# Extra TensorE work to hold the matmul clock: widened router matmuls, and filler matmuls through the attention pipeline and at the start of the expert phase

A Trainium2 kernel in raw Bass, reviewed for correctness before it was run.

## The reference

~~~python
import numpy as np
import jax
import jax.numpy as jnp
def _softmax(x, axis=-1):
    return jax.nn.softmax(x, axis=axis)
def _gelu(x):
    return jax.nn.gelu(x, approximate=True)
def _silu(x):
    return jax.nn.silu(x)
def _sigmoid(x):
    return jax.nn.sigmoid(x)
def _layernorm(x, axis=-1, eps=1e-05):
    m = jnp.mean(x, axis=axis, keepdims=True)
    v = jnp.var(x, axis=axis, keepdims=True)
    return (x - m) / jnp.sqrt(v + eps)
def _scatter_add(tgt, idx, src, axis=0):
    return tgt.at[idx].add(src)
def _segment_sum(src, seg, n):
    return jax.ops.segment_sum(src, seg, n)
kernel_name = 'mk_seq_preln_d1_jaxref_r8_724a04'
def setup_inputs(seed: int=0):
    np.random.seed(seed)
    _w = jnp.asarray
    def _L0_attn_setup():
        import jax, jax.numpy as jnp
        import numpy as np
        B, S, D, H = (4, 1024, 128, 16)
        HD = D // H
        def elu_feature_map(x):
            return jax.nn.elu(x) + 1.0
        key = jax.random.key(seed)
        k1, k2, k3 = jax.random.split(key, 3)
        x = jax.random.normal(k1, (B, S, D), dtype=jnp.float32)
        w_qkv = jax.random.normal(k2, (3 * D, D), dtype=jnp.float32) * D ** (-0.5)
        w_out = jax.random.normal(k3, (D, D), dtype=jnp.float32) * D ** (-0.5)
        return {'x': x, 'w_qkv': w_qkv, 'w_out': w_out}
    _L0_attn_in = _L0_attn_setup()
    def _L0_ffn_setup():
        import jax, jax.numpy as jnp
        import numpy as np
        import math
        B, S, H, I, E = (4, 256, 128, 512, 8)
        TOP_K = 2
        CAPACITY_FACTOR = 1.25
        key = jax.random.key(seed)
        k1, k2, k3, k4, k5 = jax.random.split(key, 5)
        x = jax.random.normal(k1, (B, S, H), dtype=jnp.float32)
        W_router = jax.random.normal(k2, (E, H), dtype=jnp.float32) * (1.0 / math.sqrt(H))
        b_router = jnp.zeros((E,), dtype=jnp.float32)
        experts_inter = jax.random.normal(k3, (E, H, I), dtype=jnp.float32) * 0.02
        experts_out = jax.random.normal(k4, (E, I, H), dtype=jnp.float32) * 0.02
        return {'x': x, 'W_router': W_router, 'b_router': b_router, 'experts_inter': experts_inter, 'experts_out': experts_out}
    _L0_ffn_in = _L0_ffn_setup()
    _d = {'L0_attn_x': _L0_attn_in['x'], 'L0_attn_w_qkv': _L0_attn_in['w_qkv'], 'L0_attn_w_out': _L0_attn_in['w_out'], 'L0_ffn_W_router': _L0_ffn_in['W_router'], 'L0_ffn_b_router': _L0_ffn_in['b_router'], 'L0_ffn_experts_inter': _L0_ffn_in['experts_inter'], 'L0_ffn_experts_out': _L0_ffn_in['experts_out']}
    _x0 = _d['L0_attn_x']
    _d['L0_attn_x'] = jax.random.normal(jax.random.fold_in(jax.random.key(seed), 1), (8, 1024, 128), dtype=_x0.dtype)
    del _x0
    return _d
def reference(L0_attn_x, L0_attn_w_qkv, L0_attn_w_out, L0_ffn_W_router, L0_ffn_b_router, L0_ffn_experts_inter, L0_ffn_experts_out):
    def _L0_attn_ref(x, w_qkv, w_out):
        import jax, jax.numpy as jnp
        import numpy as np
        B, S, D, H = (4, 1024, 128, 16)
        HD = D // H
        def elu_feature_map(x):
            return jax.nn.elu(x) + 1.0
        Bv, Sv, Dv = x.shape
        qkv = (x @ w_qkv.T).reshape(Bv, Sv, 3, H, HD)
        qkv = jnp.transpose(qkv, (2, 0, 3, 1, 4))
        q, k, v = (qkv[0], qkv[1], qkv[2])
        q = elu_feature_map(q)
        k = elu_feature_map(k)
        kv = jnp.einsum('bhsd,bhse->bhde', k, v)
        out = jnp.einsum('bhsd,bhde->bhse', q, kv)
        k_sum = k.sum(axis=2)
        normalizer = jnp.einsum('bhsd,bhd->bhs', q, k_sum)[..., None]
        normalizer = jnp.maximum(normalizer, 1e-06)
        out = (out / normalizer).transpose(0, 2, 1, 3).reshape(Bv, Sv, Dv)
        return out @ w_out.T
    def _L0_ffn_ref(x, W_router, b_router, experts_inter, experts_out):
        import jax, jax.numpy as jnp
        import numpy as np
        import math
        B, S, H, I, E = (4, 256, 128, 512, 8)
        TOP_K = 2
        CAPACITY_FACTOR = 1.25
        b, s, h = x.shape
        e = experts_inter.shape[0]
        T = b * s
        capacity = math.ceil(T / e * CAPACITY_FACTOR)
        x_flat = x.reshape(T, h)
        logits = x_flat @ W_router.T + b_router
        weights_flat = jax.nn.softmax(logits, axis=-1)
        top_vals, top_idx = jax.lax.top_k(weights_flat, TOP_K)
        topk_flat = jnp.zeros_like(weights_flat).at[jnp.arange(T)[:, None], top_idx].set(top_vals)
        routing_mask = (topk_flat > 0).astype(jnp.int32)
        order = jnp.argsort(-routing_mask, axis=0, stable=True)
        sorted_mask = jnp.take_along_axis(routing_mask, order, axis=0)
        sorted_mask = sorted_mask[:capacity]
        sorted_idx = order[:capacity]
        used_tokens = (sorted_idx * sorted_mask).reshape(-1)
        mask_flat = sorted_mask.reshape(-1).astype(x.dtype)
        inputs_tokens = x_flat[used_tokens] * mask_flat[:, None]
        inputs_tokens = inputs_tokens.reshape(capacity, e, h)
        inputs_weights = jnp.take_along_axis(topk_flat, sorted_idx, axis=0)
        hmid = jnp.einsum('ceh,ehi->cei', inputs_tokens, experts_inter)
        hmid = jax.nn.relu(hmid)
        out = jnp.einsum('cei,eih->ceh', hmid, experts_out)
        out = out * inputs_weights[:, :, None]
        combined = jnp.zeros((T, h), dtype=x.dtype).at[used_tokens].add(out.reshape(-1, h))
        return combined.reshape(b, s, h)
    x = L0_attn_x
    x = x + _L0_attn_ref(_layernorm(x, axis=-1), L0_attn_w_qkv, L0_attn_w_out)
    x = x + _L0_ffn_ref(_layernorm(x, axis=-1), L0_ffn_W_router, L0_ffn_b_router, L0_ffn_experts_inter, L0_ffn_experts_out)
    return x
_drawn_inputs = setup_inputs
def setup_inputs(seed=0):
    import zlib
    import numpy as np
    out = dict(_drawn_inputs(seed))
    spreads = {'L0_ffn_b_router': (0.0, 0.8)}
    factors = {'L0_ffn_experts_inter': 2.682}
    for name, (base, spread) in spreads.items():
        noise = np.random.default_rng([zlib.crc32(name.encode()), seed]).standard_normal(out[name].shape)
        drawn = base * np.exp(spread * noise) if base else spread * noise
        out[name] = jnp.asarray(drawn.astype(out[name].dtype))
    for name, factor in factors.items():
        out[name] = (out[name] * factor).astype(out[name].dtype)
    return out
~~~

## The kernel before

This version passed the check below.

Parts that the change does not touch are left out, as marked.

~~~python
from contextlib import ExitStack
import concourse.bass as bass
from concourse import mybir
F32 = mybir.dt.float32
F32R = mybir.dt.float32r
BF16 = mybir.dt.bfloat16
I32 = mybir.dt.int32
U32 = mybir.dt.uint32
ALU = mybir.AluOpType
ACT = mybir.ActivationFunctionType
AX = mybir.AxisListType
P = 128
HEADS = 16
TOP = 2
LN_EPS = 1e-5
NORM_MIN = 1e-6
ON_QUEUE = 16
HEAD_WARM = (14, 8)
FAR = 16384.0
class Seq:
    def __init__(self, n, parity, half):
        self.n, self.u, self.half = n, parity, half
    @staticmethod
    def fixed(n):
        return Seq(n, n % 2, n // 2)
    def shift(self, k):
        if isinstance(self.n, int):
            return Seq.fixed(self.n + k)
        v = self.u + k
        return Seq(self.n + k, v % 2, self.half + v // 2)
def wait(eng, sem, value, most=None):
    if isinstance(value, int):
        if most is not None:
            value = min(value, most)
        if value <= 0:
            return
    eng.wait_ge(sem, value)
class Chain:
    def __init__(self, eng, sem, per, first=0):
        self.eng, self.sem, self.per, self.first = eng, sem, per, first
    def begin(self, b):
        self.base, self.j = (b.n - self.first) * self.per, 0
    def tick(self, ins):
        self.j += 1
        assert self.j <= self.per
        ins.then_inc(self.sem, 1)
        return self.j
    def after(self, j):
        self.eng.wait_ge(self.sem, self.base + j)
    def link(self, ins):
        self.after(self.tick(ins))
    def end(self):
        assert self.j == self.per, (self.j, self.per)
def moe_layer(nc, x, w_qkv, w_out, w_router, b_router, w_inter, w_exp_out, out):
    NB, S, D = x.shape
    E, _, I = w_inter.shape
    TILES = S // P
    CH = 2
    TC = TILES // CH
    HD = D // HEADS
    CAP = -(-NB * S * 5 // (E * 4))
    ET = CAP // P
    PAIR = 2
    NCH = ET // PAIR
    IB = I // P
    PAY = D + 2 * E
    ROWS = NB * S * TOP
    ON = D + HEADS
    AHEAD = 2
    CHUNKS = E * NCH
    KEPT = 16
    EARLY = 4
    assert D == P and CAP % P == 0 and ET % PAIR == 0 and TC * P == 512
    x_v = x.rearrange("b (p t) d -> b p t d", p=P)
    out_v = out.rearrange("b (p t) d -> b p t d", p=P)
    shares = nc.dram_tensor("shares", [ROWS, D], F32).ap()
    shares_v = shares.rearrange("(b p t) d -> b p (t d)", b=NB, p=P)
    places = nc.dram_tensor("places", [E * CAP, PAY], F32).ap()
    blank_v = places.rearrange("(e p t) c -> e p (t c)", e=E, p=P)
    places_v = places.rearrange("(e m p t) c -> e m p (t c)", e=E, m=NCH, p=P)
    w2_v = w_exp_out.rearrange("e (c p) h -> e p c h", p=P)
    with ExitStack() as ctx:
        def sb(name, shape, dt=F32):
            return ctx.enter_context(nc.sbuf_tensor(name, shape, dt))
        def sem(name):
            return ctx.enter_context(nc.semaphore(name))
        bank = [ctx.enter_context(nc.psum_tensor(f"bank{i}", [P, 512], F32)) for i in range(8)]
        ident = sb("ident", [P, P])
        ident_bf = sb("ident_bf", [P, P], BF16)
        before = sb("before", [P, P], BF16)
        ones_bf = sb("ones_bf", [P, P], BF16)
        head_mask = sb("head_mask", [P, HEADS, HD])
        head_sel = sb("head_sel", [P, HEADS])
        number_e = sb("number_e", [P, TILES, E])
        base_e = sb("base_e", [P, TILES, E])
        bias_e = sb("bias_e", [P, E])
        w_t = sb("w_t", [P, 4, P])
        wr_t = sb("wr_t", [P, E])
        minus_one = sb("minus_one", [P, 1])
        pair_id = sb("pair_id", [P, NB, TILES])
        xs = sb("xs", [P, NB, TILES, PAY])
        stats = sb("stats", [P, AHEAD + NB, 2 * TILES, 6])
        ln = sb("ln", [P, 2, 10, 2 * TILES])
        g_sb = sb("g_sb", [P, D + 1])
        gt_sb = sb("gt_sb", [P, D])
        kvn = sb("kvn", [P, ON])
        nrm = sb("nrm", [P, CH, TC * HEADS])
        rnrm = sb("rnrm", [P, CH, TC * HEADS])
        logit = sb("logit", [P, TILES, E])
        top_val = sb("top_val", [P, TILES, 8])
        top_idx = sb("top_idx", [P, TILES, 8], U32)
        expo = sb("expo", [P, TILES, E])
        total = sb("total", [P, 3, TILES])
        chosen = sb("chosen", [P, TOP, TILES, E])
        either = sb("either", [P, TILES, E])
        taken = sb("taken", [P, E])
        base_m = sb("base_m", [P, TILES, E])
        over = sb("over", [P, TILES, E])
        place = sb("place", [P, TILES, E])
        place_k = sb("place_k", [P, TOP, TILES, E])
        mask_bf = sb("mask_bf", [P, TILES, E], BF16)
        seen = sb("seen", [P, NB + 1, E], BF16)
        choice = sb("choice", [P, TOP, TILES])
        spot = sb("spot", [P, NB, TOP, TILES], I32)
        limit = sb("limit", [P, NCH])
        needs = sb("needs", [P, NCH, E], I32)
        ends = sb("ends", [P, NB - 1], I32)
        rows = sb("rows", [P, E, PAIR, PAY])
        w2 = sb("w2", [P, 2, IB, D])
        row_tokens = sb("row_tokens", [P, KEPT, PAIR], I32)
        with nc.sbuf_tensor("pair_late", [P, NB - EARLY, TILES, TOP, D], F32) as pair_late:
            pass
        w1_hl = [sb(f"w1_{h}", [P, E, I], F32R) for h in ("hi", "lo")]
        w2_hl = [sb(f"w2_{h}", [P, E, IB, D], F32R) for h in ("hi", "lo")]
        with nc.sbuf_tensor("x1t", [P, CH, 512], F32) as x1t:
            pass
        rt_hl = [sb(f"rt_{h}", [P, 2, PAIR * P], F32R) for h in ("hi", "lo")]
        with nc.sbuf_tensor("w_raw", [P, 4, P], F32) as w_raw:
            pass
        with nc.sbuf_tensor("short", [P, NCH, E, NB - 1], F32) as short, \
                nc.sbuf_tensor("late", [P, NCH, E], F32) as late, \
                nc.sbuf_tensor("not_full", [P, NB - 1, E], F32) as not_full, \
                nc.sbuf_tensor("last_chunk", [P, NB - 1, E], F32) as last_chunk, \
                nc.sbuf_tensor("last_of", [P, NB - 1], F32) as last_of:
            pass
        yt = sb("yt", [P, 2, PAIR * P])
        with nc.sbuf_tensor("w1", [P, E, I], F32) as w1:
            pass
        hid_hl = [sb(f"hid_{h}", [P, 2, IB, PAIR * P], F32R) for h in ("hi", "lo")]
        with nc.sbuf_tensor("empty", [P, ET, PAY], F32) as empty, \
                nc.sbuf_tensor("zeros", [P, TILES * TOP * D], F32) as zeros, \
                nc.sbuf_tensor("wr_raw", [E, P], F32) as wr_raw, \
                nc.sbuf_tensor("wr_raw_t", [P, E], F32) as wr_raw_t, \
                nc.sbuf_tensor("ones_f", [P, P], F32) as ones_f, \
                nc.sbuf_tensor("centre", [P, P], F32) as centre:
            pass
        yo = sb("yo", [P, KEPT, PAIR, D])
        with nc.sbuf_tensor("pair_early", [P, EARLY, TILES, TOP, D], F32) as pair_early:
# ... lines 159 to 213 left out
        pair_summed, out_ready, out_stored = sem("pair_summed"), sem("out_ready"), sem("out_stored")
        b_t0, b_t1, b_k, b_q, b_g, b_o0, b_o1, b_y = bank
        o_bank = [b_o0, b_o1]
        def k_bank(s, c):
            return b_o0 if c == 1 and isinstance(s.n, int) and s.n == 0 else b_k
# ... lines 219 to 254 left out
        def _(sp):
# ... lines 256 to 261 left out
            sp.dma_start(wr_raw[:], w_router).then_inc(w_in, ON_QUEUE)
            sp.dma_start(bias_e[:], b_router.rearrange("(a e) -> a e", a=1).to_broadcast([P, E])).then_inc(wr_in, ON_QUEUE)
            load_x(Seq.fixed(1))
            with sp.Fori(1, NB // 2) as i:
# ... lines 266 to 302 left out
        def _(pool):
# ... lines 304 to 324 left out
            g.iota(number_e[:], pattern=[[0, TILES], [1, E]], base=0, channel_multiplier=0,
                   allow_small_or_imprecise_dtypes=True).then_inc(const_done, 1)
            g.iota(base_e[:], pattern=[[0, TILES], [CAP, E]], base=int(FAR), channel_multiplier=0,
                   allow_small_or_imprecise_dtypes=True).then_inc(const_done, 1)
            g.iota(pair_id[:], pattern=[[TOP * S, NB], [TOP, TILES]], base=0, channel_multiplier=TOP * TILES,
                   allow_small_or_imprecise_dtypes=True).then_inc(payload_ids, 1)
            g.iota(limit[:], pattern=[[PAIR * P, NCH]], base=PAIR * P, channel_multiplier=0,
                   allow_small_or_imprecise_dtypes=True).then_inc(limits_set, 1)
            def arrived(b):
                pool.wait_ge(sent[b], TILES * TOP * ON_QUEUE)
# ... lines 335 to 406 left out
        def _(pe):
            mm, turn = nc.tensor.matmul, nc.tensor.transpose
            pe.wait_ge(const_done, 8)
            pe.wait_ge(w_in, 3 * ON_QUEUE)
# ... lines 411 to 413 left out
            def plus_one(b_out):
                mm(b_out[:].rearrange("p (k n) -> p k n", n=P), ones_bf[0:1, :],
                   ones_bf[0:1, :].rearrange("p (a n) -> p a n", a=1).to_broadcast([1, TC, P]), start=True, stop=False)
            def turn_x(s, c):
                pe.wait_ge(xn_ready, s.n * CH + (c + 1))
# ... lines 419 to 422 left out
            def make_k(s, c):
                pe.wait_ge(xt_ready[c], s.n + 1)
                b = k_bank(s, c)
                if b is b_k:
                    wait(pe, phik_ready, s.n * CH + c)
                plus_one(b)
                for k in range(TC):
                    ins = mm(b[:, k * P:(k + 1) * P], xt[:, c, k * P:(k + 1) * P], w_t[:, 1, :],
                             start=False, stop=(k == TC - 1))
                ins.then_inc(k_made, 1)
            def make_q(s, c):
                pe.wait_ge(xt_ready[c], s.n + 1)
                wait(pe, phiq_ready, s.n * CH + c)
                plus_one(b_q)
                mm(b_q[:], w_t[:, 0, :], xt[:, c, :], start=False, stop=True).then_inc(q_made, 1)
            def make_g(s, c):
                pe.wait_ge(phik_ready, s.n * CH + (c + 1))
                if c == 0:
                    wait(pe, kvn_ready, s.n)
                for k in range(TC):
                    ins = mm(b_g[:, 0:D + 1], phik[:, c, k * P:(k + 1) * P], xn[:, s.u, c * TC + k, :],
                             start=(c == 0 and k == 0), stop=(c == 1 and k == TC - 1))
                ins.then_inc(g_made if c else g_half, 1)
            def turn_g(s):
                pe.wait_ge(g_kept, s.n + 1)
                turn(b_g[:, GT0:GT0 + P], g_sb[:, 0:D], ident[:]).then_inc(g_turned, 1)
            def make_kv(s):
                pe.wait_ge(gt_kept, s.n + 1)
                mm(b_g[:, KV0:KV0 + P], gt_sb[:], w_t[:, 2, :], start=True, stop=True).then_inc(kv_made, 1)
            def make_o(s, c):
                if c == 0:
                    pe.wait_ge(kvn_ready, s.n + 1)
                pe.wait_ge(phiq_ready, s.n * CH + (c + 1))
                wait(pe, o_ready, s.n * CH + c)
                for k in range(TC):
                    ins = mm(o_bank[k // 2][:, (k % 2) * 256:(k % 2) * 256 + ON],
                             phiqt[:, s.u, c, k * P:(k + 1) * P], kvn[:], start=True, stop=True)
                ins.then_inc(o_made, 1)
            def turn_o(s, c):
                pe.wait_ge(o_ready, s.n * CH + (c + 1))
                wait(pe, xt_ready[c], s.n + 2, NB)
                wait(pe, x1t_ready[c], s.n)
                for k in range(TC):
                    ins = turn(b_t[c][:, k * P:(k + 1) * P], on[:, c, k * P:(k + 1) * P], ident[:])
                ins.then_inc(o_turned[c], 1)
            def make_y(s, c):
                pe.wait_ge(ot_ready[c], s.n + 1)
                if c == 0:
                    wait(pe, places_read, s.n)
                else:
                    pe.wait_ge(x1_ready, s.n * CH + 1)
                for k in range(TC):
                    ins = mm(b_y[:, k * P:(k + 1) * P], ot[:, c, k * P:(k + 1) * P], w_t[:, 3, :],
                             start=True, stop=True)
                ins.then_inc(y_made, 1)
            def turn_x1(s, c):
                pe.wait_ge(x1_ready, s.n * CH + (c + 1))
                wait(pe, ot_ready[c], s.n + 1)
                for k in range(TC):
                    ins = turn(b_t[c][:, k * P:(k + 1) * P], xs[:, s.n, c * TC + k, 0:D], ident[:])
                ins.then_inc(x1_turned[c], 1)
            def route(s, c):
                pe.wait_ge(x1t_ready[c], s.n + 1)
                if c == 0:
                    pe.wait_ge(x1_ready, s.n * CH + CH)
                    pe.wait_ge(wr_centred, 1)
                for k in range(TC):
                    j = c * TC + k
                    ins = mm(b_y[:, j * E:(j + 1) * E], x1t[:, c, k * P:(k + 1) * P], wr_t[:],
                             start=True, stop=True)
                if c == 1:
                    ins.then_inc(logits_made, 1)
            def positions(s):
                pe.wait_ge(mask_ready, s.n + 1)
                pos = b_y[:, POS0:2 * POS0].rearrange("p (t e) -> p t e", e=E)
                mm(pos, ones_bf[:], seen[:, s.n:s.n + 1, :].to_broadcast([P, TILES, E]),
                   start=True, stop=False)
                for j in range(TILES):
                    m = mask_bf[:, j:j + 1, :]
                    if j < TILES - 1:
                        mm(pos[:, j + 1:, :], ident_bf[:], m.to_broadcast([P, TILES - 1 - j, E]),
                           start=False, stop=False)
                    ins = mm(pos, before[:], m.to_broadcast([P, TILES, E]), start=False, stop=(j == TILES - 1))
                ins.then_inc(pos_made, 1)
            def centre_w1(e):
                if e == 0:
                    pe.wait_ge(w1_in, E * ON_QUEUE)
                    pe.wait_ge(centre_set, 1)
                    pe.wait_ge(phik_ready, NB * CH)
                elif e == 1:
                    pe.wait_ge(phiq_ready, NB * CH)
                wait(pe, w1_lo_ready, e - 1)
                mm(w1_bank(e)[:], centre[:], w1[:, e, :], start=True, stop=True).then_inc(w1_centred, 1)
            def count():
                pe.wait_ge(spots_ready, NB - 1)
                mm(b_g[:, 0:(NB - 1) * E], ones_bf[:], seen[:, 1:NB, :].rearrange("p b e -> p (b e)"),
                   start=True, stop=True).then_inc(counts_made, 1)
            def head():
                a, b = Seq.fixed(0), Seq.fixed(1)
                turn_x(a, 0)
                turn_x(a, 1)
                make_k(a, 0)
                make_k(a, 1)
                make_q(a, 0)
                make_g(a, 0)
                make_q(a, 1)
                make_g(a, 1)
                turn_x(b, 0)
                turn_g(a)
                turn_x(b, 1)
                make_kv(a)
                make_o(a, 0)
                make_k(b, 0)
                make_o(a, 1)
                turn_o(a, 0)
                make_y(a, 0)
                make_k(b, 1)
                turn_o(a, 1)
                make_y(a, 1)
                turn_x1(a, 0)
                make_q(b, 0)
                turn_x1(a, 1)
                route(a, 0)
                route(a, 1)
                make_g(b, 0)
                make_q(b, 1)
                make_g(b, 1)
                positions(a)
            def step(do, t):
                if t == NB + 1:
                    count()
                do(turn_g, 1)
                do(turn_x1, 2, 1, first=1)
                do(route, 2, 0, first=1)
                if t == NB + 1:
                    centre_w1(7)
                do(make_kv, 1)
                do(route, 2, 1, first=1)
                do(make_o, 1, 0)
                if t == NB:
                    centre_w1(0)
                do(turn_x, 0, 0)
                do(make_k, 0, 0)
                do(make_o, 1, 1)
                if t == NB:
                    centre_w1(1)
                do(turn_x, 0, 1)
                do(turn_o, 1, 0)
                do(positions, 2, first=1)
                if t == NB:
                    centre_w1(2)
                    centre_w1(3)
                do(make_q, 0, 0)
                do(make_k, 0, 1)
                do(make_y, 1, 0)
                do(turn_o, 1, 1)
                if t == NB:
                    centre_w1(4)
                do(make_g, 0, 0)
                do(make_y, 1, 1)
                if t == NB:
                    centre_w1(5)
                do(make_q, 0, 1)
                do(make_g, 0, 1)
                do(turn_x1, 1, 0)
                if t == NB:
                    centre_w1(6)
            for k in range(HEAD_WARM[0]):
                turn(b_o1[:, 0:P], ident[:], ident[:])
            pe.wait_ge(w_kept, 1)
            mm(b_y[:, 0:E], ones_f[:], wr_raw_t[:], start=True, stop=True).then_inc(wr_summed, 1)
            for k in range(HEAD_WARM[1]):
                turn(b_o1[:, 0:P], ident[:], ident[:])
            head()
            run(pe, step, 2, NB + 1, (NB + 2, NB + 2))
            def products(out, weights, moving):
                terms = [(w[a], x[b]) for w, x in zip(weights, moving) for a, b in ((0, 0), (0, 1), (1, 0))]
                for j, (w, x) in enumerate(terms):
                    ins = mm(out, w, x, start=(j == 0), stop=(j == len(terms) - 1))
                return ins
            def turn_rows(c):
                e, v = c % E, c % 2
                pe.wait_ge(rows_in[e], (c // E + 1) * ON_QUEUE)
                wait(pe, rt_lo_ready, c - 1)
                for k in range(PAIR):
                    ins = turn(bank[v][:, k * P:(k + 1) * P], rows[:, e, k, 0:D], ident[:])
                ins.then_inc(r_turned, 1)
            def hidden(c):
                e, v = c % E, c % 2
                if c == 0:
                    pe.wait_ge(w1_lo_ready, E)
                if c == 1:
                    pe.wait_ge(needs_set, 1)
                pe.wait_ge(rt_lo_ready, c + 1)
                for i in range(IB):
                    ins = products(bank[2 + 2 * v + i // 2][:, (i % 2) * 256:(i % 2) * 256 + PAIR * P],
                                   [[w[:, e, i * P:(i + 1) * P] for w in w1_hl]], [[r[:, v, :] for r in rt_hl]])
                    if i % 2:
                        ins.then_inc(h_made, 1)
            def expert_out(c):
                e, v = c % E, c % 2
                if c == 0:
                    pe.wait_ge(w2_lo_ready, E)
                if c == 1:
                    pe.wait_ge(places_read, NB)
                pe.wait_ge(h_lo_ready, c * 2 + 2)
                wait(pe, yo_ready, c - 1)
                products(bank[6 + v][:, 0:PAIR * P],
                         [[w[:, e, i, :] for w in w2_hl] for i in range(IB)],
                         [[h[:, v, i, :] for h in hid_hl] for i in range(IB)]).then_inc(e_made, 1)
            def turn_y(c):
                v = c % 2
                pe.wait_ge(yt_ready, c + 1)
                for k in range(PAIR):
                    ins = turn(bank[6 + v][:, 256 + k * P:256 + (k + 1) * P], yt[:, v, k * P:(k + 1) * P], ident[:])
                ins.then_inc(y_turned, 1)
            walk(turn_rows, hidden, expert_out, turn_y)
        @block.scalar
        def _(act):
            f = nc.scalar.activation
            def first_norm(s, c):
                if c == 0:
                    act.wait_ge(ln_ready, s.n + 1)
                    wait(act, g_made, s.n - 1)
                elif isinstance(s.n, int) and s.n == 0:
                    act.wait_ge(half_normed, 1)
                    act.sem_inc(xn_ready, 1)
                    return
                for j in range(c * TC, (c + 1) * TC):
                    ins = f(xn[:, s.u, j, 0:D], xs[:, s.n, j, 0:D], ACT.Identity,
                            bias=ln[:, s.u, 9, TILES + j:TILES + j + 1], scale=ln[:, s.u, 8, TILES + j:TILES + j + 1])
                ins.then_inc(xn_ready, 1)
            def keep_xt(s, c):
                act.wait_ge(x_turned[c], s.n + 1)
                wait(act, q_made, (s.n - 1) * CH + (c + 1))
                nc.scalar.copy(xt[:, c, :], b_t[c][:]).then_inc(xt_ready[c], 1)
            def exp_k(s, c):
                act.wait_ge(k_made, s.n * CH + (c + 1))
                wait(act, phik_ready, (s.n - 1) * CH + (c + 1))
                f(kx[:, c, :], k_bank(s, c)[:], ACT.Exp, bias=minus_one[:]).then_inc(k_exp, 1)
            def exp_q(s, c):
                act.wait_ge(q_made, s.n * CH + (c + 1))
                wait(act, phiq_ready, (s.n - 1) * CH + (c + 1))
                f(qx[:, c, :], b_q[:], ACT.Exp, bias=minus_one[:]).then_inc(q_exp, 1)
            def keep_g(s):
                act.wait_ge(g_made, s.n + 1)
                wait(act, kvn_ready, s.n)
                nc.scalar.copy(g_sb[:], b_g[:, 0:D + 1]).then_inc(g_kept, 1)
            def keep_gt(s):
                act.wait_ge(g_turned, s.n + 1)
                nc.scalar.copy(gt_sb[:], b_g[:, GT0:GT0 + P]).then_inc(gt_kept, 1)
            def keep_ot(s, c):
                act.wait_ge(o_turned[c], s.n + 1)
                wait(act, y_made, (s.n - 1) * CH + (c + 1))
                nc.scalar.copy(ot[:, c, :], b_t[c][:]).then_inc(ot_ready[c], 1)
            def rough_root(s):
# ... lines 679 to 682 left out
            def keep_x1t(s, c):
                act.wait_ge(x1_turned[c], s.n + 1)
                wait(act, logits_made, s.n)
                nc.scalar.copy(x1t[:, c, :], b_t[c][:]).then_inc(x1t_ready[c], 1)
            def exp_logits(s):
                wait(act, mask_ready, s.n)
# ... lines 689 to 788 left out
        def _(dve):
# ... lines 790 to 831 left out
                ch.link(v.scalar_tensor_tensor(out=r[:, 8, :], in0=r[:, 7, :], scalar=1.5, in1=r[:, 6, :],
                                               op0=ALU.add, op1=ALU.mult))
                ch.end()
                v.scalar_tensor_tensor(out=r[:, 9, :], in0=r[:, 0, :], scalar=-0.5, in1=r[:, 8, :],
                                       op0=ALU.mult, op1=ALU.mult).then_inc(ln_ready, 1)
            def phi_k(s, c):
                dve.wait_ge(k_exp, s.n * CH + (c + 1))
                wait(dve, g_made if c else g_half, s.n)
                v.scalar_tensor_tensor(out=phik[:, c, :], in0=k_bank(s, c)[:], scalar=1.0, in1=kx[:, c, :],
                                       op0=ALU.max, op1=ALU.min).then_inc(phik_ready, 1)
            def phi_q(s, c):
                dve.wait_ge(q_exp, s.n * CH + (c + 1))
                wait(dve, o_made, (s.n - 1) * CH)
                v.scalar_tensor_tensor(out=phiqt[:, s.u, c, :], in0=b_q[:], scalar=1.0, in1=qx[:, c, :],
                                       op0=ALU.max, op1=ALU.min).then_inc(phiq_ready, 1)
            def mask_kv(s):
                dve.wait_ge(kv_made, s.n + 1)
                wait(dve, o_made, s.n * CH)
                v.tensor_tensor(kvn[:, 0:D], b_g[:, KV0:KV0 + P], head_mask[:].rearrange("p h j -> p (h j)"),
                                ALU.mult)
                v.tensor_scalar(kvn[:, D:ON], head_sel[:], g_sb[:, D:D + 1], None, ALU.mult).then_inc(kvn_ready, 1)
            def normalise_o(s, c):
                dve.wait_ge(o_made, s.n * CH + (c + 1))
                wait(dve, o_turned[c], s.n)
                ch = o_links
                if c == 0:
                    ch.begin(s)
                else:
                    ch.base, ch.j = s.n * ch.per, ch.per // 2
                def heads(h):
                    return slice(h * 2 * HEADS, (h + 1) * 2 * HEADS)
                floored = [ch.tick(v.tensor_scalar(
                    nrm[:, c, heads(h)].rearrange("p (k n) -> p k n", k=2),
                    o_bank[h][:].rearrange("p (k n) -> p k n", n=256)[:, :, D:ON], NORM_MIN, None, ALU.max))
                    for h in range(2)]
                inverse = []
                for h in range(2):
                    ch.after(floored[h])
                    inverse.append(ch.tick(v.reciprocal(rnrm[:, c, heads(h)], nrm[:, c, heads(h)])))
                for h in range(2):
                    ch.after(inverse[h])
                    src = o_bank[h][:].rearrange("p (k n) -> p k n", n=256)[:, :, 0:D]
                    r = rnrm[:, c, heads(h)].rearrange("p (k h a) -> p k h a", k=2, a=1)
                    ins = v.tensor_tensor(
                        on[:, c, h * 256:(h + 1) * 256].rearrange("p (k h j) -> p k h j", k=2, j=HD),
                        src.rearrange("p k (h j) -> p k h j", j=HD), r.to_broadcast([P, 2, HEADS, HD]), ALU.mult)
                ins.then_inc(o_ready, 1)
            def residual(s, c):
                dve.wait_ge(y_made, s.n * CH + (c + 1))
                half = xs[:, s.n, c * TC:(c + 1) * TC, 0:D]
                v.tensor_tensor(half, b_y[:].rearrange("p (t d) -> p t d", d=D), half, ALU.add).then_inc(x1_ready, 1)
                dve.wait_ge(x1_ready, s.n * CH + (c + 1))
                for k in range(TC):
                    ins = v.bn_stats(stats[:, s.n + AHEAD, c * TC + k, :], half[:, k, :])
                if c == CH - 1:
                    ins.then_inc(stats2_ready, 1)
            def bcast_e(m):
                return m[:].rearrange("p (a e) -> p a e", a=1).to_broadcast([P, TILES, E])
            def wide(m):
                return m.rearrange("p (t a) -> p t a", a=1).to_broadcast([P, TILES, E])
            def choose(s):
                dve.wait_ge(logits_made, s.n + 1)
                dve.wait_ge(ln_ready, s.n + (AHEAD + 1))
                ch = choose_links
                ch.begin(s)
                v.tensor_tensor(logit[:], b_y[:, 0:TILES * E].rearrange("p (t e) -> p t e", e=E),
                                wide(ln[:, s.u, 8, 0:TILES]), ALU.mult).then_inc(logits_kept, 1)
                dve.wait_ge(logits_kept, s.n + 1)
                ch.link(v.tensor_tensor(logit[:], logit[:], bcast_e(bias_e), ALU.add))
                for k in range(TILES):
                    ins = v.max(top_val[:, k, :], logit[:, k, :])
                ch.link(ins)
                v.tensor_tensor(expo[:], logit[:], top_val[:, :, 0:1].to_broadcast([P, TILES, E]),
                                ALU.subtract).then_inc(shifted, 1)
                for k in range(TILES):
                    ins = v.max_index(top_idx[:, k, :], top_val[:, k, :], logit[:, k, :])
                ch.link(ins)
                ch.link(v.tensor_tensor(
                    chosen[:], number_e[:].rearrange("p (a t) e -> p a t e", a=1).to_broadcast([P, TOP, TILES, E]),
                    top_idx[:, :, 0:TOP].rearrange("p t (k a) -> p k t a", a=1).to_broadcast([P, TOP, TILES, E]),
                    ALU.is_equal))
                ch.end()
                v.tensor_tensor(either[:], chosen[:, 0], chosen[:, 1], ALU.add)
            def weigh(s):
                dve.wait_ge(exps, s.n + 1)
                weight, number = xs[:, s.n, :, D:D + E], xs[:, s.n, :, D + E:PAY].bitcast(I32)
                ch = weigh_links
                ch.begin(s)
                summed = ch.tick(v.tensor_reduce(total[:, 0, :], expo[:], AX.X, ALU.add))
                v.tensor_tensor(number, chosen[:, 1], wide(pair_id[:, s.n, :]), ALU.add)
                ch.after(summed)
                ch.link(v.reciprocal(total[:, 1, :], total[:, 0, :]))
                ch.link(v.tensor_tensor(total[:, 2, :], total[:, 1, :], ln[:, s.u, 8, 0:TILES], ALU.mult))
                v.tensor_tensor(weight, expo[:], wide(total[:, 2, :]), ALU.mult)
                wait(dve, pos_made, s.n)
                v.scalar_tensor_tensor(out=mask_bf[:], in0=expo[:], scalar=0.0, in1=either[:],
                                       op0=ALU.is_gt, op1=ALU.mult).then_inc(mask_ready, 1)
                dve.wait_ge(mask_ready, s.n + 1)
                ch.link(v.scalar_tensor_tensor(out=base_m[:], in0=mask_bf[:], scalar=-FAR, in1=base_e[:],
                                               op0=ALU.mult, op1=ALU.add))
                ch.end()
            def find_places(s):
                dve.wait_ge(pos_made, s.n + 1)
                ch = place_links
                ch.begin(s)
                pos = b_y[:, POS0:2 * POS0].rearrange("p (t e) -> p t e", e=E)
                ch.tick(v.tensor_scalar(over[:], pos, float(CAP), FAR, ALU.is_ge, ALU.mult))
                v.tensor_tensor(place[:], pos, base_m[:], ALU.add).then_inc(places_read, 1)
                dve.wait_ge(places_read, s.n + 1)
                moved = ch.tick(v.tensor_tensor(place[:], place[:], over[:], ALU.add))
                v.tensor_reduce(taken[:], mask_bf[:].rearrange("p t e -> p e t"), AX.X, ALU.add)
                ch.after(moved)
                ch.link(v.tensor_tensor(
                    place_k[:].rearrange("p k t e -> p k (t e)"), chosen[:].rearrange("p k t e -> p k (t e)"),
                    place[:].rearrange("p (a t) e -> p a (t e)", a=1).to_broadcast([P, TOP, TILES * E]), ALU.mult))
                v.tensor_tensor(seen[:, s.n + 1], seen[:, s.n], taken[:], ALU.add)
                ch.link(v.tensor_reduce(choice[:], place_k[:], AX.X, ALU.add))
                ch.end()
                v.tensor_copy(spot[:, s.n], choice[:]).then_inc(spots_ready, 1)
            def keep_weights():
                dve.wait_ge(w_turned, 1)
                v.tensor_copy(w_t[:].rearrange("p c d -> p (c d)"), b_t0[:])
                v.tensor_copy(wr_raw_t[:], b_t1[:, 0:E])
                dve.wait_ge(const_done, 8)
                v.tensor_copy(ident_bf[:], ident[:]).then_inc(w_kept, 1)
                v.tensor_scalar(centre[:], ident[:], -1.0 / D, None, ALU.add).then_inc(centre_set, 1)
            def half_norm():
                dve.wait_ge(ln_ready, 1)
                for j in range(TC, TILES):
                    ins = v.tensor_scalar(xn[:, 0, j, 0:D], xs[:, 0, j, 0:D], ln[:, 0, 8, TILES + j:TILES + j + 1],
                                          ln[:, 0, 9, TILES + j:TILES + j + 1], ALU.mult, ALU.add)
                ins.then_inc(half_normed, 1)
            def centre_router():
                dve.wait_ge(wr_in, ON_QUEUE)
                dve.wait_ge(payload_ids, 1)
                dve.wait_ge(wr_summed, 1)
                v.scalar_tensor_tensor(out=wr_t[:], in0=b_y[:, 0:E], scalar=-1.0 / D, in1=wr_raw_t[:],
                                       op0=ALU.mult, op1=ALU.add).then_inc(wr_centred, 1)
            def head():
# ... lines 971 to 1008 left out
            def find_needs():
                dve.wait_ge(limits_set, 1)
                dve.wait_ge(counts_made, 1)
                v.tensor_tensor(
                    short[:], b_g[:, 0:(NB - 1) * E].rearrange("p (a b e) -> p a e b", a=1, e=E).to_broadcast([P, NCH, E, NB - 1]),
                    limit[:].rearrange("p (m a b) -> p m a b", a=1, b=1).to_broadcast([P, NCH, E, NB - 1]),
                    ALU.is_lt).then_inc(needs_chain, 1)
                dve.wait_ge(needs_chain, 1)
# ... lines 1017 to 1105 left out
_INS = ["L0_attn_x", "L0_attn_w_qkv", "L0_attn_w_out", "L0_ffn_W_router", "L0_ffn_b_router",
        "L0_ffn_experts_inter", "L0_ffn_experts_out"]
_OUTS = [((8, 1024, 128), "float32")]
def kernel(**inputs):
# ... lines 1110 to 1115 left out
    for name in _INS:
        a = _np.ascontiguousarray(inputs[name])
        arrays[f"in_{name}_dram"] = a
        args.append(nc.dram_tensor(f"in_{name}_dram", a.shape, _mybir.dt.from_np(a.dtype), kind="ExternalInput").ap())
    for i, (shape, dtype) in enumerate(_OUTS):
        dt = _mybir.dt.from_np(_np.dtype(dtype))
        args.append(nc.dram_tensor(f"out_{i}_dram", shape, dt, kind="ExternalOutput").ap())
# ... lines 1123 to 1127 left out
~~~

## The change

The change aims to stop TensorE from going idle long enough for its clock gate to drop back to half rate. The router matmul repeats its eight columns four times with a zero-step broadcast, so that each instruction streams longer, and `choose` picks the first copy. A helper `keep_clock(n)` issues n small bf16 matmuls into columns 144 to 255 of `b_o1`, which the attention output never uses. Calls are placed where the PE stream would otherwise wait: in the head, in steps 2 to 4, in the two last steps, and before the first expert chunk.

~~~diff
--- before.py
+++ after.py
@@ -69,8 +69,10 @@
     AHEAD = 2
     CHUNKS = E * NCH
     KEPT = 16
     EARLY = 4
+    WIDE = 4
+    COLD = (2, 3, 4)
     assert D == P and CAP % P == 0 and ET % PAIR == 0 and TC * P == 512
     x_v = x.rearrange("b (p t) d -> b p t d", p=P)
     out_v = out.rearrange("b (p t) d -> b p t d", p=P)
     shares = nc.dram_tensor("shares", [ROWS, D], F32).ap()
@@ -487,9 +489,11 @@
                     pe.wait_ge(x1_ready, s.n * CH + CH)
                     pe.wait_ge(wr_centred, 1)
                 for k in range(TC):
                     j = c * TC + k
-                    ins = mm(b_y[:, j * E:(j + 1) * E], x1t[:, c, k * P:(k + 1) * P], wr_t[:],
+                    ins = mm(b_y[:, j * WIDE * E:(j + 1) * WIDE * E].rearrange("p (a e) -> p a e", e=E),
+                             x1t[:, c, k * P:(k + 1) * P],
+                             wr_t[:].rearrange("p (a e) -> p a e", a=1).to_broadcast([P, WIDE, E]),
                              start=True, stop=True)
                 if c == 1:
                     ins.then_inc(logits_made, 1)
             def positions(s):
@@ -516,8 +520,11 @@
             def count():
                 pe.wait_ge(spots_ready, NB - 1)
                 mm(b_g[:, 0:(NB - 1) * E], ones_bf[:], seen[:, 1:NB, :].rearrange("p b e -> p (b e)"),
                    start=True, stop=True).then_inc(counts_made, 1)
+            def keep_clock(n):
+                for k in range(n):
+                    mm(b_o1[:, ON:256], ident_bf[:], ident_bf[:, 0:256 - ON], start=True, stop=True)
             def head():
                 a, b = Seq.fixed(0), Seq.fixed(1)
                 turn_x(a, 0)
                 turn_x(a, 1)
@@ -527,8 +534,9 @@
                 make_g(a, 0)
                 make_q(a, 1)
                 make_g(a, 1)
                 turn_x(b, 0)
+                keep_clock(24)
                 turn_g(a)
                 turn_x(b, 1)
                 make_kv(a)
                 make_o(a, 0)
@@ -546,8 +554,9 @@
                 route(a, 1)
                 make_g(b, 0)
                 make_q(b, 1)
                 make_g(b, 1)
+                keep_clock(16)
                 positions(a)
             def step(do, t):
                 if t == NB + 1:
                     count()
@@ -557,21 +566,28 @@
                 if t == NB + 1:
                     centre_w1(7)
                 do(make_kv, 1)
                 do(route, 2, 1, first=1)
+                if t in COLD:
+                    keep_clock(24)
                 do(make_o, 1, 0)
                 if t == NB:
                     centre_w1(0)
                 do(turn_x, 0, 0)
                 do(make_k, 0, 0)
+                if t == NB:
+                    keep_clock(20)
                 do(make_o, 1, 1)
                 if t == NB:
                     centre_w1(1)
                 do(turn_x, 0, 1)
                 do(turn_o, 1, 0)
+                if t == NB + 1:
+                    keep_clock(40)
                 do(positions, 2, first=1)
                 if t == NB:
                     centre_w1(2)
+                    keep_clock(20)
                     centre_w1(3)
                 do(make_q, 0, 0)
                 do(make_k, 0, 1)
                 do(make_y, 1, 0)
@@ -609,8 +625,9 @@
                 ins.then_inc(r_turned, 1)
             def hidden(c):
                 e, v = c % E, c % 2
                 if c == 0:
+                    keep_clock(30)
                     pe.wait_ge(w1_lo_ready, E)
                 if c == 1:
                     pe.wait_ge(needs_set, 1)
                 pe.wait_ge(rt_lo_ready, c + 1)
@@ -893,9 +910,9 @@
                 dve.wait_ge(logits_made, s.n + 1)
                 dve.wait_ge(ln_ready, s.n + (AHEAD + 1))
                 ch = choose_links
                 ch.begin(s)
-                v.tensor_tensor(logit[:], b_y[:, 0:TILES * E].rearrange("p (t e) -> p t e", e=E),
+                v.tensor_tensor(logit[:], b_y[:, 0:TILES * WIDE * E].rearrange("p (t e) -> p t e", e=WIDE * E)[:, :, 0:E],
                                 wide(ln[:, s.u, 8, 0:TILES]), ALU.mult).then_inc(logits_kept, 1)
                 dve.wait_ge(logits_kept, s.n + 1)
                 ch.link(v.tensor_tensor(logit[:], logit[:], bcast_e(bias_e), ALU.add))
                 for k in range(TILES):
~~~

## The check

The check is the build for the chip, then a run in the instruction-level simulator with its race detector on. The run must end, and the outputs must be finite and agree with the reference within bounds. The ways it can end:

A. it passes
B. a data race: two accesses to the same memory (SBUF, PSUM or DRAM) that nothing orders, a PSUM bank conflict among them
C. a semaphore race: a wait that different increments can meet, or an increment or clear that is not ordered with a wait and can change what the wait sees
D. deadlock or hang: instructions wait on each other for ever, whether the build finds the cycle, the simulator stops, or the run times out
E. NaN or inf turns up in an output or on the way
F. wrong values: finite, but they differ from the reference by more than the check allows
G. a read of memory that was never written or still holds another tile's data, or an access out of bounds
H. the build refuses the kernel: no space, an operand or instruction that the hardware rules do not allow, or a check of the builder such as low-precision accumulation
I. the chip stops the program with an error

## The review, before the run

**Widened router logits.** `route` now writes `b_y[:, j * WIDE * E:(j + 1) * WIDE * E]`, so eight tiles cover columns 0..255. `pos` must be [P, 8, 8], so `POS0` is 64 and positions lie in columns 64..127, on top of the logits of tiles 2 and 3.
- The overlap is ordered. `choose` reads the logits and increments `logits_kept`, on which DVE waits. `mask_ready` comes later on DVE, and `positions` begins with `pe.wait_ge(mask_ready, s.n + 1)`.
- The positions are read before `places_read`, and the next `make_y(s, 0)` waits `places_read`, so the next `route` cannot overtake them.
- The new read `[:, :, 0:E]` of a [P, 8, 32] view is [P, 8, 8]. It takes the first copy and every column has been written.
- Broadcast moving operands and 3-D outputs already appear in `plus_one` and `positions`. The values do not change.

**Filler operands.** `ident_bf` is written before `w_kept`, on which PE waits ahead of `head()`. Output and moving operand are both 112 columns wide. `start=True` clears bits over the whole bank, but `make_o` opens and closes each matmul on its own, so no partial sum is lost. No semaphore count changes and no wait is added, so no new deadlock or semaphore race arises.

**Bank of the filler.** `b_o1` is `o_bank[1]`. DVE reads it in `normalise_o`, at columns 0..143 and 256..399 on all partitions. The filler's columns are disjoint, but bank and partitions are the same. The Trainium skill's PSUM page says a TensorE write and a VectorE read of one bank and quadrant collide even at different columns. Every call after a `make_o` therefore needs an `o_ready` wait, or one that implies it, between the last `make_o` and the filler.

- First head call: no `make_o` has been issued, so there is no reader. Safe.
- Second head call: `turn_o(a, 1)` has waited `o_ready` 2. Safe.
- `t in COLD`: the previous step's `turn_o(t-2, 1)` waited for every read of batch t-2, and `make_o(t-1, 0)` comes afterwards. Safe.
- `t == NB + 1` and `hidden(0)`: `turn_o(NB-1, 1)` in step NB waited `o_ready` 16. Safe.
- `t == NB`, first call: PE issues `make_o(7, 0)`, whose last matmul brings `o_made` to 15 and releases `normalise_o(7, 0)`. Next come `centre_w1(0)`, which waits `w1_in`, `centre_set` and `phik_ready`, and then `keep_clock(20)`. None of those waits implies `o_ready` 15. That wait stands only in the following `make_o(7, 1)`. Twenty PE writes to `b_o1` are thus unordered with the DVE max and multiply that read `o_bank[1]`.
- `t == NB`, second call: it follows `make_o(7, 1)` and `turn_o(7, 0)`, which waits only `o_ready` 15. `positions(6)` waits `mask_ready` 7, which need not follow `normalise_o(7, 1)`. The wait for 16 is in `turn_o(7, 1)`, further down. The shown code again does not order the filler against the reads of that half.

The old code serialises by bank. `expert_out` waits `yo_ready` before writing columns 0..255, although the data that wait protects is in columns 256..511. Nothing visible in the old code depends on disjoint columns being sufficient.

The least trusted place is the `keep_clock(20)` between `make_o(7, 0)` and `make_o(7, 1)`. Moving it behind the `o_ready` wait, or sending the filler to a bank with no live reader, would close it. The remaining doubt is whether the detector judges by bank or only by bytes.

Chances: A 0.20, B 0.72, C 0.01, D 0.01, E 0.01, F 0.02, G 0.01, H 0.02, I 0.00.
Forecast: B

## The result

The version failed with a data race.

~~~text
PsumBankConflict: PSUM bank conflict (core 0): DVE READ(bank6) and the earlier PE WRITE(bank6) both use PSUM bank 6, partitions 0-31, and nothing orders them: the earlier instruction is PE instruction #797 and engine DVE is only synchronized with PE instructions through #776. Two engines may not access one 2048-byte PSUM bank within the same 32-partition quadrant at the same time, reads included and whether or not their bytes overlap (here partitions 0-127 on PE and 0-127 on DVE): the bank is one single-ported RAM per partition and the hardware does not arbitrate. On trn2 the NEFF runs to completion and NRT reports TRAINIUM_NC_ERROR_TYPE_PSUM_COLLISION (NRT_EXEC_COMPLETED_WITH_ERR, code 1004), a colliding read can return corrupted data and a colliding Activation or DVE write is mostly dropped; measured for every pairing of a PE write, an Activation read or write and a DVE read or write in one block, clean across quadrants and across banks. Order the two with a semaphore wait, or put them on different banks. (neuron-cc's scheduler fences such pairs, in a pass concourse does not run; Tile serializes the accesses to each PSUM bank.)
Prior Instruction I-2690 :  PE Matmult out=[dt.float32@bank6_set+144:[[512, 128], [1, 112]]] in=[dt.bfloat16@ident_bf_set:[[128, 128], [1, 112]], dt.bfloat16@ident_bf_set:[[128, 128], [1, 128]]] start_tensor_calc=True stop_tensor_calc=True tile_size=(128, 128) tile_position=(0, 0) 
Current Instruction I-6157 : DVE TensorScalarPtr out=[dt.float32@nrm_set+32:[[128, 128], [1, 32]]] in=[dt.float32@bank6_set+128:[[512, 128], [256, 2], [1, 16]], 0.000001] op0=AluOpType.max reverse0=False op1=AluOpType.bypass reverse1=False apply_transpose=False is_tensor_scalar_addr=False is_scalar_tensor_tensor=False is_tensor_tensor_scan=False negate_second_output=False  update:S[o_chain]++1
~~~

## The repair

A later version passed the same check. Against the failing version:

~~~diff
--- before.py
+++ after.py
@@ -515,33 +515,34 @@
                     pe.wait_ge(phik_ready, NB * CH)
                 elif e == 1:
                     pe.wait_ge(phiq_ready, NB * CH)
                 wait(pe, w1_lo_ready, e - 1)
                 mm(w1_bank(e)[:], centre[:], w1[:, e, :], start=True, stop=True).then_inc(w1_centred, 1)
             def count():
                 pe.wait_ge(spots_ready, NB - 1)
                 mm(b_g[:, 0:(NB - 1) * E], ones_bf[:], seen[:, 1:NB, :].rearrange("p b e -> p (b e)"),
                    start=True, stop=True).then_inc(counts_made, 1)
-            def keep_clock(n):
+            def keep_clock(n, free):
                 for k in range(n):
-                    mm(b_o1[:, ON:256], ident_bf[:], ident_bf[:, 0:256 - ON], start=True, stop=True)
+                    mm(free[:].rearrange("p (a n) -> p a n", n=P), ident_bf[:],
+                       ident_bf[:].rearrange("p (a n) -> p a n", a=1).to_broadcast([P, TC, P]), start=True, stop=True)
             def head():
                 a, b = Seq.fixed(0), Seq.fixed(1)
                 turn_x(a, 0)
                 turn_x(a, 1)
                 make_k(a, 0)
                 make_k(a, 1)
                 make_q(a, 0)
                 make_g(a, 0)
                 make_q(a, 1)
                 make_g(a, 1)
                 turn_x(b, 0)
-                keep_clock(24)
+                keep_clock(6, b_o1)
                 turn_g(a)
                 turn_x(b, 1)
                 make_kv(a)
                 make_o(a, 0)
                 make_k(b, 0)
                 make_o(a, 1)
                 turn_o(a, 0)
                 make_y(a, 0)
                 make_k(b, 1)
@@ -549,50 +550,50 @@
                 make_y(a, 1)
                 turn_x1(a, 0)
                 make_q(b, 0)
                 turn_x1(a, 1)
                 route(a, 0)
                 route(a, 1)
                 make_g(b, 0)
                 make_q(b, 1)
                 make_g(b, 1)
-                keep_clock(16)
+                keep_clock(4, b_o1)
                 positions(a)
             def step(do, t):
                 if t == NB + 1:
                     count()
                 do(turn_g, 1)
                 do(turn_x1, 2, 1, first=1)
                 do(route, 2, 0, first=1)
                 if t == NB + 1:
                     centre_w1(7)
                 do(make_kv, 1)
                 do(route, 2, 1, first=1)
                 if t in COLD:
-                    keep_clock(24)
+                    keep_clock(6, b_o1)
                 do(make_o, 1, 0)
                 if t == NB:
                     centre_w1(0)
                 do(turn_x, 0, 0)
                 do(make_k, 0, 0)
                 if t == NB:
-                    keep_clock(20)
+                    keep_clock(5, b_t1)
                 do(make_o, 1, 1)
                 if t == NB:
                     centre_w1(1)
                 do(turn_x, 0, 1)
                 do(turn_o, 1, 0)
                 if t == NB + 1:
-                    keep_clock(40)
+                    keep_clock(10, b_o1)
                 do(positions, 2, first=1)
                 if t == NB:
                     centre_w1(2)
-                    keep_clock(20)
+                    keep_clock(5, b_t1)
                     centre_w1(3)
                 do(make_q, 0, 0)
                 do(make_k, 0, 1)
                 do(make_y, 1, 0)
                 do(turn_o, 1, 1)
                 if t == NB:
                     centre_w1(4)
                 do(make_g, 0, 0)
                 do(make_y, 1, 1)
@@ -620,19 +621,19 @@
                 e, v = c % E, c % 2
                 pe.wait_ge(rows_in[e], (c // E + 1) * ON_QUEUE)
                 wait(pe, rt_lo_ready, c - 1)
                 for k in range(PAIR):
                     ins = turn(bank[v][:, k * P:(k + 1) * P], rows[:, e, k, 0:D], ident[:])
                 ins.then_inc(r_turned, 1)
             def hidden(c):
                 e, v = c % E, c % 2
                 if c == 0:
-                    keep_clock(30)
+                    keep_clock(8, b_o1)
                     pe.wait_ge(w1_lo_ready, E)
                 if c == 1:
                     pe.wait_ge(needs_set, 1)
                 pe.wait_ge(rt_lo_ready, c + 1)
                 for i in range(IB):
                     ins = products(bank[2 + 2 * v + i // 2][:, (i % 2) * 256:(i % 2) * 256 + PAIR * P],
                                    [[w[:, e, i * P:(i + 1) * P] for w in w1_hl]], [[r[:, v, :] for r in rt_hl]])
                     if i % 2:
                         ins.then_inc(h_made, 1)
~~~

## Why

The fault is the new call in `step`:

`if t == NB:`
`    keep_clock(20)`

It stands after `do(make_o, 1, 0)` and before `do(make_o, 1, 1)`. `keep_clock` writes `b_o1[:, ON:256]`, columns 144 to 255 of bank 6. `normalise_o` reads the same bank through `o_bank[1]`.

The message fits this call.
- **Reader.** The DVE instruction writes `nrm_set+32` and reads `bank6_set+128`. A half of `nrm` is 64 wide, so offset 32 is c = 0, h = 1. The instruction is the `ALU.max` of `normalise_o(s, 0)` on columns 128..143 and 384..399.
- **Writer.** The PE instruction writes `bank6_set+144`, 112 columns, from `ident_bf`. That is a filler.
- **Distance.** DVE is synchronised through PE #776 and the writer is #797, 21 later. At `t == NB`, `make_o(7, 0)` ends with the matmul that increments `o_made`. Then come one matmul of `centre_w1(0)` and 20 fillers, 21 in all. Batch 8 does not exist, so `turn_x` and `make_k` should add nothing. The body of `do` is left out, but the count agrees.

The order of events is as follows. `make_o(7, 0)` brings `o_made` to 15, which releases `normalise_o(7, 0)` on DVE. PE goes on. `centre_w1(0)` waits for `w1_in`, `centre_set` and `phik_ready`, and none of these says that DVE has finished with bank 6. The wait that does, `wait(pe, o_ready, s.n * CH + c)` with value 15, stands in `make_o(7, 1)`, after the fillers. Nor does the DVE read wait for the fillers. The two are unordered both ways. The bytes are disjoint, but the check goes by bank and quadrant.

The other calls do not fit the reader named. A COLD call precedes the `make_o` whose `o_made` DVE awaits, and the earlier reads were awaited by the last `turn_o(…, 1)`. The second `t == NB` call comes after `turn_o(7, 0)`, which waits `o_ready` 15, so it cannot conflict with a c = 0 read.

In the repair, the lines that remove the reported fault are the `free` argument and `keep_clock(5, b_t1)` at the first `t == NB` place. This is a cure. The last read of bank 1 before it is `keep_x1t(6, 1)`, and `route(6, 1)` has already waited `x1t_ready[1]` 7 on PE. Earlier reads by `keep_xt` and `keep_ot` are closed by the waits in `make_k` and `make_y`. The next reader, `keep_ot(7, 1)`, waits for `o_turned[1]`, which `turn_o(7, 1)` raises after the fillers in PE order.

The second `t == NB` call moved to `b_t1` as well. It came after `make_o(7, 1)` and before the `o_ready` 16 wait in `turn_o(7, 1)`, so it had the same shape. The run stopped before showing it as a fault of its own. `positions(6)` waits `mask_ready` 7 and `centre_w1(2)` waits `w1_lo_ready` 1 before it, and whether either covers `normalise_o(7, 1)` depends on code that is left out.

The other calls keep `b_o1`. Their smaller counts and the full-bank 512-column output (24 × 112 = 2688 columns became 6 × 512 = 3072) have nothing to do with the fault. Writing the whole bank is harmless there, because every earlier read has been awaited and the bank holds no result still to be read. The widened router matmul is untouched by the repair.

Moving only the two `t == NB` calls and leaving the 112-column form elsewhere should also pass; not run.

## On a chip

Yes, it can do harm. The Trainium skill's PSUM page measures a TensorE write against a VectorE read on one bank and quadrant, disjoint columns included, as a `PSUM_COLLISION` with status 1004 and says that colliding readers mostly get wrong data, with fewer wrong elements for smaller footprints; the reads here are those for the normaliser and output of the last batch. Whether the two streams overlap in time in this kernel on a chip was not run.

## The review in hindsight

The review was right in letter, place and mechanism. The deciding step was to check every `keep_clock` call separately for a wait between the last `make_o` and the filler. At the first `t == NB` call it concluded "None of those waits implies `o_ready` 15". The tool then named a c = 0 read of bank 6 against a filler, at exactly the distance that one `centre_w1` matmul and 20 fillers give.

It also set the disjoint columns aside correctly, by judging the filler by bank and quadrant. It cleared the head, COLD, `t == NB + 1` and `hidden(0)` calls, and the repair leaves all of these on `b_o1`. It left the second `t == NB` call at "does not order" in the shown code, which is as far as the text reaches.

The remaining doubt, "whether the detector judges by bank or only by bytes", is settled by the message: "whether or not their bytes overlap". The argument has one small gap, at the second `t == NB` call: `centre_w1(2)` also waits `w1_lo_ready` 1 before it, which the review does not weigh; the code that raises that semaphore is left out.

## What to carry to other kernels

When filler or warm-up matmuls are added, treat each call as a real write of the whole PSUM bank, and find at that very place the wait that ends every other engine's access to the bank. Unused columns of a live bank are no refuge: the Trainium skill's PSUM page and the checker both go by bank and 32-partition quadrant. One helper may be safe at most of its call sites and race at the one that falls between a producing matmul and the wait for its reader, so check each site. A candidate bank needs its last reader already awaited, and also no open accumulation group that `start=True` would break, no data still wanted, and a next reader that is ordered after the fillers.
